# Four conditioned layers: gated FFN, LoRA experts, bias experts, sign-weight experts

A Trainium2 kernel in raw Bass, and a series of changes to it. Each change is traced through the code, then its result is given.

The kernel takes 64 blocks of 32 rows by 512 features through four layers, in four groups of four 128-row tiles, with the activations kept in `x_all`. In each layer a block conditioning step fills chunks in `cT`, `cS`, `xs` or PSUM banks, and a feed-forward or expert step then updates `x_all`. The tensor engine does matmuls and transposes into the eight banks of `ps`; the scalar and vector engines evacuate the banks and, with the Pool engine, split values into high and low F32R parts and compute softmax routing. The sync, scalar and Pool queues issue the DMAs. Each engine has its own instruction stream, and explicit semaphores counted per group and per chunk order every hand-over and every reuse of a buffer or bank.

## The inputs

The reference program's inputs, by name, type and shape:

~~~text
x: float32 [64, 32, 512]
cond_128: float32 [64, 128]
fside_S_0: float32 [32]
L0_cond_W0: float32 [128, 128]
L0_cond_b0: float32 [128]
L0_cond_W1: float32 [128, 128]
L0_cond_b1: float32 [128]
L0_cond_W2: float32 [128, 8]
L0_cond_b2: float32 [8]
L0_cond_weight: float32 [8, 32, 32, 1]
L0_cond_bias_k: float32 [8, 32]
L0_ffn_W_gate: float16 [1792, 512]
L0_ffn_W_up: float16 [1792, 512]
L0_ffn_W_down: float16 [512, 1792]
L1_cond_weight: float32 [32, 8, 9]
L1_cond_c_weight: float32 [32, 128]
L1_ffn_W_base: float32 [512, 512]
L1_ffn_b_base: float32 [512]
L1_ffn_W_router: float32 [8, 512]
L1_ffn_A_stack: float32 [8, 16, 512]
L1_ffn_B_stack: float32 [8, 512, 16]
L2_cond_W0: float32 [128, 128]
L2_cond_b0: float32 [128]
L2_cond_W1: float32 [128, 128]
L2_cond_b1: float32 [128]
L2_cond_W2: float32 [128, 8]
L2_cond_b2: float32 [8]
L2_cond_weight: float32 [8, 32, 32, 1]
L2_cond_bias_k: float32 [8, 32]
L2_ffn_router_weight: float32 [64, 512]
L2_ffn_router_bias: float32 [64]
L2_ffn_expert_bias: float32 [64, 512]
L3_cond_W0: float32 [128, 128]
L3_cond_b0: float32 [128]
L3_cond_W1: float32 [128, 128]
L3_cond_b1: float32 [128]
L3_cond_W2: float32 [128, 8]
L3_cond_b2: float32 [8]
L3_cond_weight: float32 [8, 32, 32, 1]
L3_cond_bias_k: float32 [8, 32]
L3_ffn_weight: float32 [512, 512]
L3_ffn_bias: float32 [512]
L3_ffn_gate_w: float32 [8, 512]
L3_ffn_in_channel_scale: float32 [8, 512]
L3_ffn_out_channel_scale: float32 [8, 512]
~~~

## The kernel

This version passes the check below. Parts that the changes do not touch are left out, as marked.

~~~python
from contextlib import ExitStack
import concourse.bass as bass
from concourse import mybir
F32 = mybir.dt.float32
F32R = mybir.dt.float32r
ALU = mybir.AluOpType
ACT = mybir.ActivationFunctionType
AX = mybir.AxisListType.X
P = 128
D = 512
S = D // P
ROWS = 32
NB = 64
TB = P // ROWS
NT = NB // TB
GT = 4
G = NT // GT
GB = GT * TB
TOK = GT * P
K = 8
HID = 128
FF = 1792
M = FF // P
E1, RANK, TOP1 = 8, 16, 2
LORA_SCALE = 32.0 / RANK
AR = E1 * RANK + E1
E2 = 64
LOWEST = -3.0e38
E3 = 8
NPAD = 96
QUAD = 32
TAPS, PAD = 9, 4
CB = 3
DT, CG = 4, 8
Q = ROWS // CG
WIN = 64
ds = bass.ds
def build(nc, A, out):
    ctx = ExitStack()
    with ctx:
        def sb(name, shape, dt=F32):
            return ctx.enter_context(nc.sbuf_tensor(name, shape, dt))
        def sem(name):
            return ctx.enter_context(nc.semaphore(name))
        def views(t, *widths):
            at, out = 0, []
            for w in widths:
                out.append(t[:, at:at + w])
                at += w
            return out
# ... lines 51 to 53 left out
        with ExitStack() as first:
            cS = [first.enter_context(nc.sbuf_tensor(f"cS{n}", [P, GT, D], F32)) for n in range(2)]
        c_hi = sb("c_hi", [P, S, TOK], F32R)
        c_lo = sb("c_lo", [P, S, TOK], F32R)
        with ExitStack() as first:
            def sb0(name, dt):
                return first.enter_context(nc.sbuf_tensor(name, [P, 2, TOK], dt))
            silu, hff, h_hi, h_lo = sb0("silu", F32), sb0("hff", F32), sb0("h_hi", F32R), sb0("h_lo", F32R)
        with ExitStack() as first:
            cS += [first.enter_context(nc.sbuf_tensor(f"cS{n}", [P, GT, D], F32)) for n in (2, 3)]
# ... lines 64 to 71 left out
        with ExitStack() as early:
            pack_d = early.enter_context(nc.sbuf_tensor("pack_d", [P, 3 * HID + 3 * K], F32))
            h1 = early.enter_context(nc.sbuf_tensor("h1", [P, 3, NB], F32))
            h2 = early.enter_context(nc.sbuf_tensor("h2", [P, 3, NB], F32))
            att_m = early.enter_context(nc.sbuf_tensor("att_m", [NB, 3, NT * K], F32))
            strip2 = early.enter_context(nc.sbuf_tensor("strip2", [NB, TB, ROWS], F32))
            place2 = early.enter_context(nc.sbuf_tensor("place2", [NB, G, TB], F32))
            strip_sum = early.enter_context(nc.sbuf_tensor("strip_sum", [NB, 2, GT], F32))
            group_sum = early.enter_context(nc.sbuf_tensor("group_sum", [NB, 3, G], F32))
        net_w1, net_w2 = views(pack_d, 3 * HID, 3 * K)
        stg = sb("stg", [P, Q, GB, WIN + 2])
        pack_b = sb("pack_b", [NB, 3 * K + P + NT * K + ROWS])
        b2, selrep, jmask, fside = views(pack_b, 3 * K, P, NT * K, ROWS)
        pack_c = sb("pack_c", [P, 3 * K * ROWS + 3 * ROWS + TB + P + ROWS])
        wk, kbias, bmask, ident, cwT = views(pack_c, 3 * K * ROWS, 3 * ROWS, TB, P, ROWS)
        wk = wk.rearrange("p (i k o) -> p i k o", i=3, k=K)
        att = sb("att", [NB, 3, K])
        att_bc = sb("att_bc", [P, 3, NT * K])
        attT = sb("attT", [P, 3, NB])
        btab = sb("btab", [NB, 4, ROWS])
        st0 = sb("st0", [NB, 2, 3])
        wconv = sb("wconv", [P, Q, 2, S, CG])
        biasN = sb("biasN", [P, 4 * NT])[:, 0:NT]
# ... lines 95 to 99 left out
        with ExitStack() as first:
            wl0 = first.enter_context(nc.sbuf_tensor("wl0", [P, M, 2 * S * P + D], F32R))
# ... lines 102 to 106 left out
        with ExitStack() as first:
            def sb1(name, shape):
                return first.enter_context(nc.sbuf_tensor(name, shape, F32))
# ... lines 110 to 134 left out
        y_dram = nc.dram_tensor("y_dram", (2, NB, ROWS * S, WIN), F32).ap()
        w_dram = nc.dram_tensor("w_dram", (ROWS, S, CB * P), F32).ap()
        x_dram = nc.dram_tensor("x_dram", (NB * ROWS, D), F32).ap()
        bias_dram = nc.dram_tensor("bias_dram", (NB, 4, ROWS), F32).ap()
        ps = ctx.enter_context(nc.psum_tensor("ps", [P, 8, 512], F32))
        def bank(i):
            return ps[:, i, :]
        def halves(g):
            return (c_hi_odd, c_lo_odd) if g % 2 else (c_hi, c_lo)
# ... lines 144 to 146 left out
        def bias_of(l, g):
            return bias_odd if l == 3 and g % 2 else bias_bc[:]
        def bias_ready(l, g):
            if l < 3:
                return s_bias_bc[l], 16 * (g + 1)
            return (s_bias3_odd if g % 2 else s_bias3_even), 16 * (g // 2 + 1)
        early_x = stg[:].rearrange("p q b n -> p (q b n)")
        def xT(g):
            if g < 2:
                return early_x[:, g * GT * D:(g + 1) * GT * D].rearrange("p (b n) -> p b n", b=TB)
            return xs[:] if g == 2 else osc[:]
        def blk_of(l, g):
            return blk_odd if l == 3 and g % 2 else blk
        exps3, shares3 = [bank(4)[:, n * P:n * P + GT * E3].rearrange("p (j e) -> p j e", e=E3) for n in (2, 3)]
        def cT3(g):
            return xs if g % 2 else cT
# ... lines 163 to 194 left out
        s_bias_dram = sem("s_bias_dram")
        s_dve_step = sem("s_dve_step")
        s_pool_step = sem("s_pool_step")
        s_staged = [sem(f"s_staged{i}") for i in range(2)]
        s_bias_bc = [sem(f"s_bias_bc{i}") for i in range(2)]
        s_blk = [sem(f"s_blk{i}") for i in range(4)]
        s_cond_mm = [sem(f"s_cond_mm{i}") for i in range(4)]
        s_cT = [sem(f"s_cT{i}") for i in range(4)]
        s_product = [sem(f"s_product{i}") for i in range(4)]
        s_x_new = [sem(f"s_x_new{i}") for i in range(4)]
        s_c_hi = sem("s_c_hi")
        s_c_lo_pool = sem("s_c_lo_pool")
        s_c_lo_dve = sem("s_c_lo_dve")
# ... lines 208 to 233 left out
        s_x_dram = [sem(f"s_x_dram{g}") for g in range(G)]
        s_xT = [sem(f"s_xT{g}") for g in range(G)]
        s_cS = sem("s_cS")
        s_c_turned = sem("s_c_turned")
        s_lgT2 = sem("s_lgT2")
        s_logits2 = sem("s_logits2")
        s_cS_scaled = sem("s_cS_scaled")
        s_cS_added = [sem(f"s_cS_added{g}") for g in range(G)]
        s_rcat_zero = sem("s_rcat_zero")
        s_router3 = sem("s_router3")
        s_lgT3 = sem("s_lgT3")
        s_logits3 = sem("s_logits3")
        s_shifted3 = sem("s_shifted3")
# ... lines 247 to 262 left out
        COND = {0: 0, 2: 1, 3: 2}
        UPPER = [4, 5, 6, 7]
        ORDER3 = (3, 0, 1, 2)
        MIXED2 = 4 * (G - 1) + 4 * G
        LOADS23 = 16 * 8
        POOL_LOWS, DVE_LOWS = (0, 1), (2, 3)
        LOWS = (0, 2, 3, 1)
        def chunk_of(t, s):
            return bank(4 + s) if s in DVE_LOWS else t[:, s]
        def low_written(g, s, by_pool, by_dve):
            return (by_dve, 2 * g + DVE_LOWS.index(s) + 1) if s in DVE_LOWS else (by_pool, 2 * g + s + 1)
        def order2(g):
            return tuple((max(g - 1, 0) + n) % GT for n in range(GT))
        def base2(g):
            return GT if g == 0 else 0
        def experts_bank(g, j):
            return bank((5, 6, 7, g)[j])
        def cT2(g):
            return cS[G - 1] if g == 0 else cT
        HALVES = (slice(0, D // 2), slice(D // 2, D))
        STG = 16 * Q * DT
        WLOADS = 16 * 2 * CB * Q
        LOADS1 = 16 * 10
        @block.sync
        def _(sp):
# ... lines 288 to 290 left out
            sp.dma_start(pack_d[:], A["pack_d"]).then_inc(s_pack_d, 16)
            sp.dma_start(pack_c[:], A["pack_c"]).then_inc(s_pack_c, 16)
            sp.dma_start(xs[:], xd[:, 0:GT, :]).then_inc(s_staged[0], 16)
            def bias(l, g):
                if l == 3 and g == 0:
# ... lines 296 to 323 left out
            def spill(g):
                sp.wait_ge(s_x_new[1], GT * (g + 1))
                dst = x_dram[g * TOK:(g + 1) * TOK].rearrange("(j p) n -> p j n", p=P)
                sp.dma_start(dst, x_all[:, g * GT:(g + 1) * GT, :]).then_inc(s_x_dram[g], 16)
# ... lines 328 to 401 left out
        def _(pool):
            pool.memset(wconv[:], 0.0).then_inc(s_wconv_zero, 1)
            def weights(m0, m1):
                for m in range(m0, m1):
                    pool.dma_start(wl0[:, m, :], A["wl0"][m]).then_inc(s_slice[m], 16)
            chain = [0]
            def step(ins):
                chain[0] += 1
                ins.then_inc(s_pool_step, 1)
                pool.wait_ge(s_pool_step, chain[0])
# ... lines 412 to 418 left out
            def split_c(g):
                for s in POOL_LOWS:
                    pool.wait_ge(s_c_hi, S * g + s + 1)
                    pool.tensor_tensor(c_lo[:, s], cT[:, s], c_hi[:, s].bitcast(F32), ALU.subtract).then_inc(s_c_lo_pool, 1)
            def block_diagonal(l, g):
                if l == 3 and g > 0:
                    if g > 1:
                        pool.wait_ge(s_cond_mm[l], (g - 1) * S)
                elif not isinstance(g, int) or g > 0:
                    pool.wait_ge(s_cond_mm[l], g * S)
                elif l > 0:
                    pool.wait_ge(s_cond_mm[0], G * S)
                dst = blk_of(l, g)
                pool.tensor_tensor(dst[:].rearrange("p j (b o) -> p j b o", b=TB),
                                   agg[:, COND[l], ds(g * GT, GT)].unsqueeze(2).broadcast_to([P, GT, TB, ROWS]),
                                   bmask.unsqueeze(1).unsqueeze(3).broadcast_to([P, GT, TB, ROWS]),
                                   ALU.mult).then_inc(s_blk[l], 1)
            built = [0]
            def mask(o, a, b, op):
                built[0] += 1
                pool.tensor_tensor(o, a, b, op).then_inc(s_masks2, 1)
                pool.wait_ge(s_masks2, built[0])
# ... lines 441 to 468 left out
            for n, (dt, at) in enumerate(((0, 1), (DT - 1, WIN))):
                pool.memset(stg[dt * ROWS:(dt + 1) * ROWS, :, :, at:at + 1], 0.0).then_inc(s_pad, 1)
                pool.wait_ge(s_pad, n + 1)
            def part(g):
                pool.wait_ge(s_x_new[0], GT * (g + 1))
                for j in range(g * GT, (g + 1) * GT):
                    if j >= 2:
                        pool.wait_ge(s_y[j % 2], 16 * (j // 2))
                    pool.tensor_copy(halves_x[:, j % 2],
                                     x_all[:, j, :].rearrange("p (s c h) -> p h s c", s=S, h=2)).then_inc(s_parted, 1)
            for g in range(1, G):
                block_diagonal(0, g)
                split_c(g)
                part(g - 1)
            def base_bias(g):
                for j in range(g * GT, (g + 1) * GT):
                    pool.tensor_tensor(x_all[:, j, :], x_all[:, j, :], bbase[:], ALU.add).then_inc(s_base_bias, 1)
            pool.wait_ge(s_weights1, LOADS1)
            pool.wait_ge(s_parted, NT - GT)
# ... lines 488 to 505 left out
            def add_scaled(g):
                pool.wait_ge(s_x_new[2], GT * (g + 1))
                pool.wait_ge(s_cS_scaled, GT * (g + 1))
                pool.dma_start(x_all[:, g * GT:(g + 1) * GT, :], cS[g][:], accum_op=ALU.add).then_inc(s_cS_added[g], 16)
# ... lines 510 to 518 left out
            def bias_3(g):
                pool.wait_ge(s_cond_mm[3], S * (g + 1))
                pool.dma_start(x_all[:, g * GT:(g + 1) * GT, :], A["bias3"].unsqueeze(1).broadcast_to([P, GT, D]),
                               accum_op=ALU.add).then_inc(s_bias3[g], 16)
# ... lines 523 to 544 left out
        def _(pe):
            def mm(o, l, r, start=True, stop=True):
                return pe.matmul(o, l, r, start=start, stop=stop)
            def cols(j):
                return slice(j * P, (j + 1) * P)
# ... lines 550 to 556 left out
            for i in range(3):
                pe.wait_ge(s_gelu, 3 + i + 1)
                mm(bank(6)[0:NB, i * K:(i + 1) * K], h2[:, i], net_w2[:, i * K:(i + 1) * K]).then_inc(s_mlp, 1)
            pe.wait_ge(s_set, 2)
            for n in range(5):
                mm(bank(7)[:, 0:P], ones[:], ones[:])
            pe.wait_ge(s_att, 7)
            mm(bank(3)[:, 0:NT * K], selrep, att_m[:, 0]).then_inc(s_att_spread, 1)
            pe.wait_ge(s_pack_c, 16)
            pe.transpose(bank(0)[:, 0:NB], att_m[:, 0], ident[0:NB, 0:NB]).then_inc(s_att_turned, 1)
            pe.wait_ge(s_att, 9)
            mm(bank(2)[:, 0:NT * K], strip2[:].rearrange("b c o -> b (c o)"), att_m[:, 1])
            mm(bank(2)[:, NT * K:2 * NT * K], selrep, att_m[:, 2]).then_inc(s_att_spread, 1)
            for i in (1, 2):
                ins = pe.transpose(bank(1)[:, (i - 1) * NB:i * NB], att_m[:, i], ident[0:NB, 0:NB])
            ins.then_inc(s_att_turned, 1)
            pe.wait_ge(s_terms, 1)
            mm(bank(0), ones[:], terms).then_inc(s_bias0, 1)
            def nothing():
                pass
            def cond_chunk(l, g, s, b):
                for j in range(GT):
                    x = x_all[:, g * GT + j, cols(s)] if l == 3 else xs[:, j, cols(s)]
                    ins = mm(bank(b)[:, cols(j)], x, blk_of(l, g)[:, j])
                ins.then_inc(s_cond_mm[l], 1)
            def cond(l, g, banks, before):
                if l == 3:
                    pe.wait_ge(s_cS_added[g], 16)
                else:
                    pe.wait_ge(s_staged[l], 16 * (g + 1))
                pe.wait_ge(s_blk[l], g + 1)
                for s, b in enumerate(banks):
                    before[s]()
                    cond_chunk(l, g, s, b)
            def gate_up(g, m):
                n = g * M + m
                pe.wait_ge(s_slice[m], 16)
                if m >= 2:
                    pe.wait_ge(s_h, n - 1)
                b = 4 + 2 * (m % 2)
                def product(u, c, s):
                    first, last = s == 0 and c is c_hi, s == (LOWS[-1] if m == 0 else S - 1) and c is c_lo
                    ins = mm(bank(b + u), wl0[:, m, cols(u * S + s)], c[:, s], first, last)
                    if last:
                        ins.then_inc((s_gate, s_up)[u], 1)
                if m == 0:
                    for s in range(S):
                        pe.wait_ge(s_c_hi, S * g + s + 1)
                        product(0, c_hi, s)
                        if s == 0:
                            pe.wait_ge(s_cT[0], S * g + 2)
                        product(1, c_hi, s)
                    for s in LOWS:
                        pe.wait_ge(*low_written(g, s, s_c_lo_pool, s_c_lo_dve))
                        product(0, c_lo, s)
                    for s in LOWS:
                        product(1, c_lo, s)
                    return
                for u in range(2):
                    for s in range(S):
                        product(u, c_hi, s)
                        product(u, c_lo, s)
            def down(g, m):
                pe.wait_ge(s_h_lo, g * M + m + 1)
                w = wl0[:, m, 2 * S * P:2 * S * P + D]
                for j in range(GT):
                    mm(bank(j), h_hi[:, m % 2, cols(j)], w, start=m == 0, stop=False)
                    ins = mm(bank(j), h_lo[:, m % 2, cols(j)], w, start=False, stop=m == M - 1)
                    if m == M - 1:
                        ins.then_inc(s_product[0], 1)
            def conv(g, q):
                if q == 0:
                    pe.wait_ge(s_staged[1], STG * (g + 1))
                for h in range(2):
                    ins = mm(bank(4 + q)[h * WIN:(h + 1) * WIN].rearrange("p (b a) -> p b a", a=ROWS),
                             wconv[:, q].rearrange("p t r o -> p (t r o)"),
                             stg[:, q, :, 1 + h * ROWS:1 + (h + 1) * ROWS])
                ins.then_inc(s_cond_mm[1], 1)
            def layer0(g, more):
                for m in range(M):
                    gate_up(g, m)
                    if m >= 1 and (more or m < M - 1):
                        down(g, m - 1)
                pe.wait_ge(s_h, g * M + M - 1)
                if more:
                    cond(0, g + 1, UPPER, [nothing, nothing, lambda: pe.wait_ge(s_h, g * M + M), nothing])
                else:
                    pe.wait_ge(s_wconv, WLOADS)
                    conv(0, 0)
                    conv(0, 1)
                    down(g, M - 2)
                    pe.wait_ge(s_h, g * M + M)
                    conv(0, 2)
                    conv(0, 3)
                down(g, M - 1)
            pe.wait_ge(s_staged[0], 16)
            for ready, js in ((s_blk_half, (0, 1)), (s_blk[0], (2, 3))):
                pe.wait_ge(ready, 1)
                for s in range(S):
                    for j in js:
                        ins = mm(bank(4 + s)[:, cols(j)], xs[:, j, cols(s)], blk[:, j])
                    if 3 in js:
                        ins.then_inc(s_cond_mm[0], 1)
            pe.wait_ge(s_attT, 2)
            for l, i in COND.items():
# ... lines 662 to 677 left out
            def base(g, js, chunks=range(S)):
                for j in js:
                    for s in chunks:
                        mm(bank(j), cT[:, s, cols(j)], wbase[:, s], s == 0, False)
            def turn_hm(g, b):
                for j in range(GT):
                    ins = pe.transpose(bank(b)[:, cols(j)], hm[:, j], ident)
                ins.then_inc(s_hm_turned, 1)
# ... lines 686 to 689 left out
            def layer1(g):
# ... lines 691 to 698 left out
                lora_a_router(g + 1)
                pe.wait_ge(s_x_new[1], GT * (g + 1))
            def mix_rows(g, places):
                for n in places:
                    j = order2(g)[n]
                    at = slice(j * ROWS, (j + 1) * ROWS)
                    if g == 1:
                        pe.wait_ge(s_x_new[1], GT * (G - 1) + j + 1)
                    if g >= 2 and n == GT - 1:
                        pe.wait_ge(s_x_new[2], GT * (g - 1))
                    for b in range(TB):
                        ins = mm(bank(base2(g) + j)[b * ROWS:(b + 1) * ROWS], agg[at, 1, g * GT + b], xT(g)[at, b])
                    ins.then_inc(s_cond_mm[2], 1)
            def turn_c(g, places=range(GT)):
                for n in places:
                    j = order2(g)[n]
                    pe.wait_ge(s_cS, GT * g + n + 1)
                    for s in range(S):
                        ins = pe.transpose(bank(base2(g) + j)[:, cols(s)], cS[g][:, j, cols(s)], ident)
                    ins.then_inc(s_c_turned, 1)
            def router2(g):
                pe.wait_ge(s_cT[2], GT * (g + 1))
                for s in range(S):
                    c = cT2(g)[:, s].rearrange("p (a h n) -> p h a n", a=2, h=2)
                    for h in range(2):
                        ins = mm(bank(4)[h * E2:(h + 1) * E2, 0:2 * P], wr2[:, s, 0:E2], c[:, h], s == 0, s == S - 1)
                ins.then_inc(s_router2, 1)
            def turn_logits2(g):
                pe.wait_ge(s_lgT2, g + 1)
                for a in range(2):
                    ins = pe.transpose(bank(4)[:, (2 + a) * P:(3 + a) * P], lgT2[:, cols(a)], ident)
                ins.then_inc(s_logits2, 1)
            def turn_weights(g):
                pe.wait_ge(s_wcat, g + 1)
                for a in range(2):
                    ins = pe.transpose(bank(4)[:, cols(a)], wcat[:, 2 * a:2 * a + 2].rearrange("p j e -> p (j e)"), ident)
                ins.then_inc(s_wcat_turned, 1)
            def experts2(g, a):
                pe.wait_ge(s_wT2, g + 1)
                for h in range(2):
                    e = slice(h * E2, (h + 1) * E2)
                    mm(experts_bank(g, 2 * a + h), wT2[e, cols(a)], eb2[e]).then_inc(s_product[2], 1)
# ... lines 741 to 763 left out
            def layer2(g):
                if g:
                    turn_c(g + 1, (0, 1, 2))
                    turn_weights(g)
                    turn_c(g + 1, (3,))
                    experts2(g, 0)
                pe.wait_ge(s_cT[2], GT * (g + 1) + 1)
                experts2(g, 1)
                router2(g + 1)
                if g + 2 < G:
                    pe.wait_ge(s_xT[g + 2], 16 * GT)
                    mix_rows(g + 2, (0, 1, 2))
                turn_logits2(g + 1)
                if g + 2 < G:
                    mix_rows(g + 2, (3,))
            def last2(g):
                pe.wait_ge(s_cS_added[0], 16)
                pe.wait_ge(s_blk[3], 1)
                for s in ORDER3:
                    if s == ORDER3[-1]:
                        pe.wait_ge(s_x_new[2], GT * g)
                    cond_chunk(3, 0, s, s)
                turn_weights(g)
                experts2(g, 0)
                pe.wait_ge(s_cT[3], 1)
                experts2(g, 1)
                router3(0)
            def router3(g):
                pe.wait_ge(s_cT[3], S * (g + 1))
                for s in range(S):
                    for j in range(GT):
                        ins = mm(bank(4)[j * QUAD:(j + 1) * QUAD, 0:P], wr3[:, s, 0:QUAD], cT3(g)[:, s, cols(j)],
                                 s == 0, s == S - 1)
                ins.then_inc(s_router3, 1)
            def turn_logits3(g):
                pe.wait_ge(s_lgT3, g + 1)
                pe.transpose(bank(4)[:, P:2 * P], lgT, ident).then_inc(s_logits3, 1)
            def sign_product(g, j, chunks=range(S)):
                hi, lo = halves(g)
                if chunks[0] == 0:
                    pe.wait_ge(s_osc, GT * g + j + 1)
                passes = [(part, s) for s in chunks for part in (hi, lo)]
                if j == 0:
                    passes = [(hi, s) for s in chunks] + [(lo, s) for s in LOWS]
                for part, s in passes:
                    if j == 0 and part is hi:
                        pe.wait_ge(s_scaled_hi, S * g + s + 1)
                    if j == 0 and part is lo:
                        pe.wait_ge(*low_written(g, s, s_scaled_lo_pool, s_scaled_lo_dve))
                    first, last = s == 0 and part is hi, s == (S - 1 if j else LOWS[-1]) and part is lo
                    ins = mm(bank(j), part[:, s, cols(j)], sgn[:, s], first, last)
                if last:
                    ins.then_inc(s_product[3], 1)
            def turn_routing(g):
                pe.wait_ge(s_rcat, g + 1)
                for j in range(GT):
                    ins = pe.transpose(bank(5)[:, cols(j)], rcat[:, j], ident)
                ins.then_inc(s_rcat_turned, 1)
            def in_scales(g):
                pe.wait_ge(s_wT3, g + 1)
                for s in range(S):
                    mm(bank(4 + s), in_w[:, cols(s)], wT[:]).then_inc(s_in_scale, 1)
            def out_scales(g, js=range(GT)):
                for j in js:
                    if g == 0:
                        pe.wait_ge(s_cT[3], S + j + 1)
                    if g:
                        pe.wait_ge(s_rescaled, GT * (g - 1) + j + 1)
                    mm(bank(j), wT[:, cols(j)], out_w[:]).then_inc(s_out_scale, 1)
            def cond3(g, second):
                free = [(lambda s=s: pe.wait_ge(s_scaled, S * (g - 1) + s + 1)) for s in POOL_LOWS]
                free += [(lambda s=s: pe.wait_ge(s_scaled_lo_dve, 2 * (g - 1) + s + 1)) for s in range(2)]
                cond(3, g, UPPER, [free[0], free[1], lambda: (second(), free[2]()), free[3]])
# ... lines 837 to 844 left out
            pe.wait_ge(s_cS_added[1], 16)
            pe.wait_ge(s_blk[3], 2)
            for s in range(S):
                if s == S - 1:
                    pe.wait_ge(s_x_new[2], NT)
                cond_chunk(3, 1, s, s)
                if s == 0:
                    turn_logits3(0)
            turn_routing(0)
            pe.wait_ge(s_w_hi, 3)
            pe.wait_ge(s_w_lo, 2)
            pe.wait_ge(s_wT3, 1)
            out_scales(0, (0,))
            in_scales(0)
            out_scales(0, (1, 2))
            for g in range(G - 1):
                sign_product(g, 0)
                if g == 0:
                    out_scales(0, (3,))
                sign_product(g, 1, (0,))
                router3(g + 1)
                sign_product(g, 1, (1, 2))
                turn_logits3(g + 1)
                sign_product(g, 1, (3,))
                sign_product(g, 2)
                turn_routing(g + 1)
                sign_product(g, 3, (0, 1))
                in_scales(g + 1)
                if g + 2 == G:
                    out_scales(g + 1, (0,))
                sign_product(g, 3, (2, 3))
                out_scales(g + 1, (0, 1, 2) if g + 2 < G else (1, 2))
                if g + 2 < G:
                    cond3(g + 2, lambda: out_scales(g + 1, (3,)))
                else:
                    sign_product(g + 1, 0)
                    out_scales(g + 1, (3,))
            for j in range(1, GT - 1):
# ... lines 883 to 891 left out
        def _(act):
            def copy(o, i):
                return act.activation(o, i, ACT.Copy)
            act.dma_start(pack_b[:], A["pack_b"]).then_inc(s_pack_b, 16)
# ... lines 896 to 898 left out
            for n, dst in enumerate((h1, h2)):
                for i in range(3):
                    at = 3 * n + i
                    act.wait_ge(s_mlp, at + 1)
                    act.activation(dst[:, i], bank(at)[:, 0:NB], ACT.Gelu, bias=net_b[:, at:at + 1]).then_inc(s_gelu, 1)
            act.wait_ge(s_att, 3)
            act.activation(att[:], att[:], ACT.Exp).then_inc(s_aexp, 1)
            act.wait_ge(s_att_turned, 1)
            copy(attT[:, 0], bank(0)[:, 0:NB]).then_inc(s_attT, 1)
            act.wait_ge(s_att_turned, 2)
            copy(attT[:, 1:3].rearrange("p i n -> p (i n)"), bank(1)[:, 0:2 * NB]).then_inc(s_attT, 1)
            act.activation(scrap[:], scrap[:], ACT.Silu)
            act.wait_ge(s_bias0, 1)
            copy(bias_bc[:], bank(0)).then_inc(s_bias_bc[0], 16)
            copy(att_bc[:, 1:3].rearrange("p i n -> p (i n)"), bank(2)[:, 0:2 * NT * K]).then_inc(s_att_bc, 1)
            act.wait_ge(s_mix0, 3)
            copy(att_bc[:, 0], bank(3)[:, 0:NT * K]).then_inc(s_att_bc, 1)
            def split_c(g):
                for s in range(S):
                    act.wait_ge(s_cT[0], S * g + s + 1)
                    copy(c_hi[:, s], chunk_of(cT, s)).then_inc(s_c_hi, 1)
            def layer0(g, more):
                for m in range(M):
                    n = g * M + m
                    act.wait_ge(s_gate, n + 1)
                    act.activation(silu[:, m % 2], bank(4 + 2 * (m % 2)), ACT.Silu).then_inc(s_silu, 1)
                    act.wait_ge(s_h, n + 1)
                    copy(h_hi[:, m % 2], hff[:, m % 2]).then_inc(s_h_hi, 1)
                if more:
                    split_c(g + 1)
            split_c(0)
            act.wait_ge(s_bias_mm, 1)
            copy(btab[:].rearrange("b l o -> b (l o)"), bank(1)[0:NB, 0:4 * ROWS]).then_inc(s_btab, 1)
            copy(biasN, bank(1)[:, P:P + NT]).then_inc(s_biasN, 1)
            with act.Fori(0, G - 1) as g:
                layer0(g, True)
            layer0(G - 1, False)
            def exp(s_ready, s_done, g, width):
                act.wait_ge(s_ready, g + 1)
                act.activation(ex[:, :, 0:width], lg[:, :, 0:width], ACT.Exp).then_inc(s_done, 1)
            for g in range(G):
                exp(s_shifted1, s_exp1, g, E1)
                act.wait_ge(s_hm_turned, g + 1)
                copy(hmT[:], bank(4 if g < G - 1 else 3)).then_inc(s_hmT, 1)
                if g == 2:
                    act.wait_ge(s_weights23, LOADS23)
                    act.wait_ge(s_product[0], G * GT)
                    for dst, src in ((in_w, inc3), (out_w, outc3)):
                        copy(dst[:], src[:]).then_inc(s_w_hi, 1)
                    act.activation(sgn[:], wsg[:], ACT.Sign).then_inc(s_w_hi, 1)
            def rows_out(g, places):
                for n in places:
                    j = order2(g)[n]
                    act.wait_ge(s_cond_mm[2], GT * g + n + 1)
                    act.activation(cS[g][:, j], bank(base2(g) + j), ACT.Identity,
                                   bias=biasN[:, g * GT + j:g * GT + j + 1]).then_inc(s_cS, 1)
            def layer2(g):
                act.wait_ge(s_router2, g + 1)
                act.activation(lgT2[:], bank(4)[:, 0:2 * P], ACT.Identity, bias=rbT).then_inc(s_lgT2, 1)
                if 0 < g < G - 1:
                    rows_out(g + 1, (0, 1))
                exp(s_shifted2, s_exp2, g, E2)
                if 0 < g < G - 1:
                    rows_out(g + 1, (2, 3))
                act.wait_ge(s_wcat_turned, g + 1)
                copy(wT2[:], bank(4)[:, 0:2 * P]).then_inc(s_wT2, 1)
                if g == 0:
                    rows_out(1, range(GT))
                act.wait_ge(s_share, g + 1)
                act.wait_ge(s_c_turned, GT * (g + 1))
                for j in range(GT):
                    act.activation(cS[g][:, j], cS[g][:, j], ACT.Copy, scale=stat[:, 3, j:j + 1]).then_inc(s_cS_scaled, 1)
            act.wait_ge(s_biasN, 1)
            rows_out(0, range(GT))
            for g in range(G):
                layer2(g)
            for g in range(G):
                act.wait_ge(s_router3, g + 1)
                copy(lgT, bank(4)[:, 0:P]).then_inc(s_lgT3, 1)
                act.wait_ge(s_shifted3, g + 1)
                act.activation(exps3, lg[:, :, 0:E3], ACT.Exp).then_inc(s_exp3, 1)
                act.wait_ge(s_rcat_turned, g + 1)
                copy(wT[:], bank(5)).then_inc(s_wT3, 1)
                def high(n):
                    act.wait_ge(s_scaled, S * g + n + 1)
                    if g == 1 and n == 0:
                        act.wait_ge(s_cS_added[2], 16)
                    copy(halves(g)[0][:, n], chunk_of(cT3(g), n)).then_inc(s_scaled_hi, 1)
                def out_scale(j):
                    act.wait_ge(s_out_scale, GT * g + j + 1)
                    copy(osc[:, j], bank(j)).then_inc(s_osc, 1)
                if g == 0:
                    out_scale(0)
                high(0)
                if g == G - 1:
                    out_scale(0)
                for n in range(1, S):
                    high(n)
                for j in range(0 if 0 < g < G - 1 else 1, GT):
                    out_scale(j)
        @block.vector
        def _(dve):
            def tt(o, a, b, op):
                return dve.tensor_tensor(o, a, b, op)
            dve.memset(scrap[:], 0.0).then_inc(s_set, 1)
# ... lines 1004 to 1006 left out
            dve.wait_ge(s_mlp, 9)
            tt(flat, bank(6)[0:NB, 0:3 * K], b2, ALU.add).then_inc(s_att, 1)
            dve.wait_ge(s_att, 1)
            dve.tensor_reduce(st0[:, 0], att[:], AX, ALU.max).then_inc(s_att, 1)
# ... lines 1011 to 1028 left out
            for n in range(2):
# ... lines 1030 to 1034 left out
                dve.wait_ge(s_mix0, 2 * n + 1)
                dve.tensor_reduce(agg[:, 0, js], prod0[:, js].rearrange("p j k o -> p j o k"), AX, ALU.add).then_inc(s_mix0, 1)
                dve.wait_ge(s_mix0, 2 * n + 2)
                half = [P, GT // 2, TB, ROWS]
                tt(blk[:, js].rearrange("p j (b o) -> p j b o", b=TB), agg[:, 0, js].unsqueeze(2).broadcast_to(half),
                   bmask.unsqueeze(1).unsqueeze(3).broadcast_to(half), ALU.mult).then_inc(s_blk_half if n == 0 else s_blk[0], 1)
            def cond(l, g, banks):
                dve.wait_ge(*bias_ready(l, g))
                for s in range(S):
                    dve.wait_ge(s_cond_mm[l], S * g + s + 1)
                    tt(chunk_of(cT, s), bank(banks[s]), bias_bc[:], ALU.add).then_inc(s_cT[l], 1)
            def cond1(g):
                def turn(q):
                    dve.wait_ge(s_cond_mm[1], Q * g + q + 1)
                    if q >= 2:
                        dve.wait_ge(s_cT[1], Q * g + q - 1)
                    dve.transpose(tr[:, q % 2], bank(4 + q)).then_inc(s_turned1, 1)
                def add(q):
                    dve.wait_ge(s_turned1, Q * g + q + 1)
                    t = tr[:, q % 2].rearrange("p (b s o) -> p s b o", s=S, o=CG)
                    v = bias_bc[:].rearrange("p (b o) -> p b o", o=ROWS)[:, :, q * CG:(q + 1) * CG]
                    o = cT[:].rearrange("p s (b o) -> p s b o", o=ROWS)[:, :, :, q * CG:(q + 1) * CG]
                    tt(o, t, v.unsqueeze(1).broadcast_to([P, S, GB, CG]), ALU.add).then_inc(s_cT[1], 1)
                dve.wait_ge(s_bias_bc[1], 16 * (g + 1))
                for two in ((0, 1), (2, 3)):
                    for q in two:
                        turn(q)
                    for q in two:
                        add(q)
            def residual(l, g, js=range(GT)):
                for j in js:
                    dve.wait_ge(s_product[l], GT * g + j + 1)
                    xt = x_all[:, ds(g * GT + j, 1), :]
                    tt(xt, xt, bank(j).unsqueeze(1), ALU.add).then_inc(s_x_new[l], 1)
            def split_c(g):
                for s in DVE_LOWS:
                    dve.wait_ge(s_c_hi, S * g + s + 1)
                    tt(c_lo[:, s], chunk_of(cT, s), c_hi[:, s].bitcast(F32), ALU.subtract).then_inc(s_c_lo_dve, 1)
            def layer0(g, more):
                for m in range(M):
                    n = g * M + m
                    dve.wait_ge(s_silu, n + 1)
                    dve.wait_ge(s_up, n + 1)
                    tt(hff[:, m % 2], silu[:, m % 2], bank(5 + 2 * (m % 2)), ALU.mult).then_inc(s_h, 1)
                    dve.wait_ge(s_h_hi, n + 1)
                    tt(h_lo[:, m % 2], hff[:, m % 2], h_hi[:, m % 2].bitcast(F32), ALU.subtract).then_inc(s_h_lo, 1)
                if more:
                    cond(0, g + 1, UPPER)
                    split_c(g + 1)
                else:
                    cond1(0)
                dve.wait_ge(s_x, 16)
                residual(0, g)
            cond(0, 0, UPPER)
            split_c(0)
            dve.wait_ge(s_btab, 1)
            tt(btab[:, 1], btab[:, 1], fside, ALU.add).then_inc(s_btab, 1)
            with dve.Fori(0, G - 1) as g:
                layer0(g, True)
            layer0(G - 1, False)
            def bc(v, n):
                return v.unsqueeze(2).broadcast_to([P, GT, n])
            def alone():
                dve.memset(scrap[:], 0.0)
# ... lines 1099 to 1138 left out
            with dve.Fori(0, G - 1) as g:
                route1(g)
                cond1(g + 1)
                dve.wait_ge(s_base_bias, GT * (g + 1))
                residual(1, g)
            def store_c(g):
                for n, j in enumerate(order2(g)):
                    dve.wait_ge(s_c_turned, GT * g + n + 1)
                    dve.tensor_copy(cT2(g)[:, :, j * P:(j + 1) * P],
                                    bank(base2(g) + j).rearrange("p (s n) -> p s n", s=S)).then_inc(s_cT[2], 1)
            route1(G - 1)
            store_c(0)
            def route2(g):
# ... lines 1152 to 1168 left out
                link(dve.tensor_reduce(stat[:, 1], ex[:], AX, ALU.add))
                link(dve.reciprocal(stat[:, 2], stat[:, 1]))
                dve.wait_ge(s_wcat, g + 1)
                tt(stat[:, 3], tsum, stat[:, 2], ALU.mult).then_inc(s_share, 1)
                assert link.count[0] == PER2
            def final2(g):
                for j in range(GT):
                    dve.wait_ge(s_product[2], GT * g + j + 1)
                    xt = x_all[:, g * GT + j, :]
                    dve.scalar_tensor_tensor(xt, experts_bank(g, j), stat[:, 2, j:j + 1], xt, ALU.mult,
                                             ALU.add).then_inc(s_x_new[2], 1)
            def cond3(g, chunks, first=0):
                dve.wait_ge(*bias_ready(3, g))
                for n, (s, b) in enumerate(chunks, first):
                    dve.wait_ge(s_cond_mm[3], S * g + n + 1)
                    tt(cT3(g)[:, s], bank(b), bias_of(3, g), ALU.add).then_inc(s_cT[3], 1)
            for g in range(G):
                route2(g)
# ... lines 1187 to 1256 left out
def kernel(**inputs):
# ... lines 1258 to 1261 left out
    def cols(a):
        return a.reshape(*a.shape[:-1], P, S).swapaxes(-1, -2).reshape(a.shape)
    def rows(a):
        return a.reshape(P, S, a.shape[-1])
    def everywhere(a):
        return np.broadcast_to(a, (P, *a.shape))
    conds = ("L0_cond_", "L2_cond_", "L3_cond_")
    def nets(what):
        return [v[c + what] for c in conds]
    def padded(a, n):
        o = np.zeros((*a.shape[:-1], n), a.dtype)
        o[..., :a.shape[-1]] = a
        return o
    b2 = np.broadcast_to(np.concatenate([v[c + "b2"] for c in conds]), (NB, 3 * K))
    wk = np.stack([np.tile(v[c + "weight"][..., 0].transpose(2, 0, 1), (TB, 1, 1)) for c in conds], 1)
    kbias = np.stack([np.tile(v[c + "bias_k"], (NT, 1)) for c in conds], 1)
# ... lines 1278 to 1291 left out
    def four(a):
        o = np.zeros((4, P // 4, a.shape[1]), a.dtype)
        o[:, :a.shape[0]] = a
        return o.reshape(P, -1)
    gu = np.stack([v["L0_ffn_W_gate"], v["L0_ffn_W_up"]])
    gu = gu.reshape(2, M, P, P, S).transpose(1, 3, 0, 4, 2).reshape(M, P, 2 * S * P)
    dn = cols(np.ascontiguousarray(v["L0_ffn_W_down"].T)).reshape(M, P, D)
    def beside(*parts):
        return np.concatenate([a.reshape(a.shape[0], -1) for a in parts], 1)
    a_r = np.concatenate([v["L1_ffn_A_stack"].reshape(E1 * RANK, D), v["L1_ffn_W_router"]])
    host = {
        "x": cols(v["x"].reshape(NB * ROWS, D)),
        "pack_a": beside(v["cond_128"].T, *nets("W0"), *nets("b0"), *nets("b1")),
        "pack_d": beside(*nets("W1"), *nets("W2")),
        "pack_b": beside(b2, selrep, jmask, np.broadcast_to(v["fside_S_0"], (NB, ROWS))),
        "pack_c": beside(wk, kbias, bmask, np.eye(P, dtype=np.float32), v["L1_cond_c_weight"].T),
        "bbase": everywhere(cols(v["L1_ffn_b_base"])), "wl0": np.concatenate([gu, dn], 2),
        "wconv": wconv.reshape(P, CB, P), "wbase": cols(rows(v["L1_ffn_W_base"].T)), "war": rows(a_r.T),
        "wlb": cols(v["L1_ffn_B_stack"].transpose(0, 2, 1).reshape(E1 * RANK, D)),
        "wr2": padded(rows(v["L2_ffn_router_weight"].T), NPAD), "rb2": everywhere(v["L2_ffn_router_bias"]),
        "eb2": np.tile(cols(v["L2_ffn_expert_bias"]), (2, 1)),
        "wr3": padded(rows(v["L3_ffn_gate_w"].T), NPAD),
# ... lines 1314 to 1318 left out
    for name, a in host.items():
        a = np.ascontiguousarray(a)
        arrays["in_" + name] = a
        aps[name] = nc.dram_tensor("in_" + name, a.shape, mybir.dt.from_np(a.dtype), kind="ExternalInput").ap()
    out = nc.dram_tensor("out_x", (NB * ROWS, D), F32, kind="ExternalOutput").ap()
# ... lines 1324 to 1328 left out
~~~

## The check

Each version is built for the chip and then run in the instruction-level simulator with its race detector on. The run must end, and the outputs must be finite and agree with the reference within bounds. A version can fail by a data race (a PSUM bank conflict among them), a semaphore race, a deadlock, NaN or inf, wrong values, a read of memory that it has not written, or a refusal by the build. The simulator fills memory that was never written with NaN and refuses most reads of bytes that still belong to an earlier tile.

## Change 1, to the kernel above

~~~diff
--- before.py
+++ after.py
@@ -990,11 +990,12 @@
                 if g == 0:
                     out_scale(0)
                 high(0)
-                if g == G - 1:
+                high(1)
+                if g > 0:
                     out_scale(0)
-                for n in range(1, S):
-                    high(n)
-                for j in range(0 if 0 < g < G - 1 else 1, GT):
+                high(2)
+                high(3)
+                for j in range(1, GT):
                     out_scale(j)
         @block.vector
         def _(dve):
@@ -1042,7 +1043,7 @@
                 dve.wait_ge(*bias_ready(l, g))
                 for s in range(S):
                     dve.wait_ge(s_cond_mm[l], S * g + s + 1)
-                    tt(chunk_of(cT, s), bank(banks[s]), bias_bc[:], ALU.add).then_inc(s_cT[l], 1)
+                    tt(cT[:, s], bank(banks[s]), bias_bc[:], ALU.add).then_inc(s_cT[l], 1)
             def cond1(g):
                 def turn(q):
                     dve.wait_ge(s_cond_mm[1], Q * g + q + 1)
~~~

The change makes the scalar engine run `out_scale(0)` between `high(1)` and `high(2)` for every group after the first, and makes the vector engine's `cond` write every chunk to `cT[:, s]`. Two things are to be checked: whether `out_scale(0)`'s wait on `s_out_scale` can be met before `high(2)` and `high(3)` run, and whether both `split_c` readers of `chunk_of(cT, s)` find the biased sum there.

`out_scale(0)` waits for `s_out_scale` at `GT * g + 1`, which the tensor engine's `out_scales(g, ...)` raises. For groups 1 to 3 that call itself waits on `s_rescaled` at `GT * (g - 1) + j + 1`, a count of the group before. The tensor engine's first wait for this group's `s_scaled_hi` stands in `sign_product(g, 0)`, which it issues after `out_scales(g, ...)` has begun with tile 0. No wait printed on that path asks for `high(2)` or `high(3)`, so the printed lines show no circle here.

`cond` now stores the biased sums of chunks 2 and 3 in `cT[:, 2]` and `cT[:, 3]`. `chunk_of(cT, s)` returns `bank(4 + s)` for `s` in `DVE_LOWS = (2, 3)`. The scalar `copy(c_hi[:, s], chunk_of(cT, s))` and the vector subtraction into `c_lo[:, s]` therefore both read banks 6 and 7, which hold the conditioning matmuls' sums without `bias_bc`.

The waits on `s_cT[0]` pass, but the addition they count wrote other bytes. In all four groups, 256 of the 512 features enter gate and up without their bias: finite, wrong values.

Verdict: it gives wrong values.

Result: the version gave wrong values.

~~~text
output 0 (64, 32, 512): relative error 6.323e-02 (under 2e-2 is asked for); farthest at (46, 24, 295): -1945.8045654296875 for -2227.558837890625
~~~

## Change 2, to the kernel above

~~~diff
--- before.py
+++ after.py
@@ -856,24 +856,23 @@
             pe.wait_ge(s_wT3, 1)
             out_scales(0, (0,))
             in_scales(0)
-            out_scales(0, (1, 2))
+            out_scales(0, (1, 2, 3))
+            pe.wait_ge(s_scaled, 1)
+            router3(1)
             for g in range(G - 1):
                 sign_product(g, 0)
-                if g == 0:
-                    out_scales(0, (3,))
-                sign_product(g, 1, (0,))
-                router3(g + 1)
-                sign_product(g, 1, (1, 2))
+                if g:
+                    router3(g + 1)
+                sign_product(g, 1, (0, 1))
                 turn_logits3(g + 1)
-                sign_product(g, 1, (3,))
-                sign_product(g, 2)
+                sign_product(g, 1, (2, 3))
+                sign_product(g, 2, (0, 1, 2))
                 turn_routing(g + 1)
+                sign_product(g, 2, (3,))
                 sign_product(g, 3, (0, 1))
                 in_scales(g + 1)
-                if g + 2 == G:
-                    out_scales(g + 1, (0,))
                 sign_product(g, 3, (2, 3))
-                out_scales(g + 1, (0, 1, 2) if g + 2 < G else (1, 2))
+                out_scales(g + 1, (0, 1, 2))
                 if g + 2 < G:
                     cond3(g + 2, lambda: out_scales(g + 1, (3,)))
                 else:
@@ -916,7 +915,7 @@
             def split_c(g):
                 for s in range(S):
                     act.wait_ge(s_cT[0], S * g + s + 1)
-                    copy(c_hi[:, s], chunk_of(cT, s)).then_inc(s_c_hi, 1)
+                    copy(c_hi[:, s], cT[:, s]).then_inc(s_c_hi, 1)
             def layer0(g, more):
                 for m in range(M):
                     n = g * M + m
@@ -983,7 +982,7 @@
                     act.wait_ge(s_scaled, S * g + n + 1)
                     if g == 1 and n == 0:
                         act.wait_ge(s_cS_added[2], 16)
-                    copy(halves(g)[0][:, n], chunk_of(cT3(g), n)).then_inc(s_scaled_hi, 1)
+                    copy(halves(g)[0][:, n], cT3(g)[:, n]).then_inc(s_scaled_hi, 1)
                 def out_scale(j):
                     act.wait_ge(s_out_scale, GT * g + j + 1)
                     copy(osc[:, j], bank(j)).then_inc(s_osc, 1)
~~~

The change moves `router3`, `out_scales` and `turn_routing` among the tensor engine's sign products, and makes the scalar engine's high copies read `cT[:, s]` and `cT3(g)[:, n]` for all chunks. Two things are to be checked: whether those slices hold the finished chunk for every `s` when the copies read them, and whether `router3(1)` writes `bank(4)` only after its `in_scales(0)` result is consumed.

On the vector engine `cond(0, 0, UPPER)` writes `chunk_of(cT, s)`: `cT[:, 0]` and `cT[:, 1]` for the first two chunks, `bank(6)` and `bank(7)` for `s` in `DVE_LOWS = (2, 3)`. Each addition raises `s_cT[0]` by one. The scalar engine's `split_c(0)` waits for `s + 1` and now copies `cT[:, s]`.

At `s = 2` the wait for 3 is met by the addition that wrote `bank(6)`. `cT[:, 2]` is not its destination, and `cond1`, which fills all four slices, stands later in the vector queue, after the loop over groups. The copy into `c_hi[:, 2]` reads a part of `cT` that has not been written. In layer 3 `cond3` writes `cT3(g)[:, s]` for every `s`, so those later copies read written memory; where the scaled chunks land is in lines left out.

`in_scales(0)` fills banks 4 to 7, and `router3(1)` follows `pe.wait_ge(s_scaled, 1)`. That is the count on which `high(0)` takes chunk 0, and `cond3` guards reuse of bank 4 with the same formula, `S * (g - 1) + s + 1`. This place holds, but layer 0 has already failed.

Verdict: it reads memory that it has not written, or goes out of bounds.

Result: the version read memory that it had not written, or went out of bounds.

~~~text
RuntimeError: Attempt to read data for sbuf tensor cT (id: 8) accessed memory that's uninitialized
~~~

## Change 3, to the kernel above

~~~diff
--- before.py
+++ after.py
@@ -237,6 +237,7 @@
         s_c_turned = sem("s_c_turned")
         s_lgT2 = sem("s_lgT2")
         s_logits2 = sem("s_logits2")
+        s_cT_last = sem("s_cT_last")
         s_cS_scaled = sem("s_cS_scaled")
         s_cS_added = [sem(f"s_cS_added{g}") for g in range(G)]
         s_rcat_zero = sem("s_rcat_zero")
@@ -275,6 +276,11 @@
             return tuple((max(g - 1, 0) + n) % GT for n in range(GT))
         def base2(g):
             return GT if g == 0 else 0
+        UPDATES2 = (3, 0, 1, 2)
+        def dve_places(g):
+            return GT if g < 2 else GT - 1
+        def stored(g):
+            return sum(dve_places(n) for n in range(g))
         def experts_bank(g, j):
             return bank((5, 6, 7, g)[j])
         def cT2(g):
@@ -705,7 +711,7 @@
                     if g == 1:
                         pe.wait_ge(s_x_new[1], GT * (G - 1) + j + 1)
                     if g >= 2 and n == GT - 1:
-                        pe.wait_ge(s_x_new[2], GT * (g - 1))
+                        pe.wait_ge(s_x_new[2], GT * (g - 2) + 1)
                     for b in range(TB):
                         ins = mm(bank(base2(g) + j)[b * ROWS:(b + 1) * ROWS], agg[at, 1, g * GT + b], xT(g)[at, b])
                     ins.then_inc(s_cond_mm[2], 1)
@@ -717,7 +723,9 @@
                         ins = pe.transpose(bank(base2(g) + j)[:, cols(s)], cS[g][:, j, cols(s)], ident)
                     ins.then_inc(s_c_turned, 1)
             def router2(g):
-                pe.wait_ge(s_cT[2], GT * (g + 1))
+                pe.wait_ge(s_cT[2], stored(g + 1))
+                if g >= 2:
+                    pe.wait_ge(s_cT_last, g - 1)
                 for s in range(S):
                     c = cT2(g)[:, s].rearrange("p (a h n) -> p h a n", a=2, h=2)
                     for h in range(2):
@@ -767,15 +775,13 @@
                     turn_weights(g)
                     turn_c(g + 1, (3,))
                     experts2(g, 0)
-                pe.wait_ge(s_cT[2], GT * (g + 1) + 1)
+                pe.wait_ge(s_cT[2], stored(g + 1) + 1)
                 experts2(g, 1)
                 router2(g + 1)
                 if g + 2 < G:
                     pe.wait_ge(s_xT[g + 2], 16 * GT)
-                    mix_rows(g + 2, (0, 1, 2))
+                    mix_rows(g + 2, range(GT))
                 turn_logits2(g + 1)
-                if g + 2 < G:
-                    mix_rows(g + 2, (3,))
             def last2(g):
                 pe.wait_ge(s_cS_added[0], 16)
                 pe.wait_ge(s_blk[3], 1)
@@ -952,6 +958,11 @@
                     act.wait_ge(s_cond_mm[2], GT * g + n + 1)
                     act.activation(cS[g][:, j], bank(base2(g) + j), ACT.Identity,
                                    bias=biasN[:, g * GT + j:g * GT + j + 1]).then_inc(s_cS, 1)
+            def store_last(g):
+                j = order2(g)[GT - 1]
+                act.wait_ge(s_c_turned, GT * (g + 1))
+                copy(cT2(g)[:, :, j * P:(j + 1) * P],
+                     bank(base2(g) + j).rearrange("p (s n) -> p s n", s=S)).then_inc(s_cT_last, 1)
             def layer2(g):
                 act.wait_ge(s_router2, g + 1)
                 act.activation(lgT2[:], bank(4)[:, 0:2 * P], ACT.Identity, bias=rbT).then_inc(s_lgT2, 1)
@@ -964,6 +975,8 @@
                 copy(wT2[:], bank(4)[:, 0:2 * P]).then_inc(s_wT2, 1)
                 if g == 0:
                     rows_out(1, range(GT))
+                elif g + 1 < G:
+                    store_last(g + 1)
                 act.wait_ge(s_share, g + 1)
                 act.wait_ge(s_c_turned, GT * (g + 1))
                 for j in range(GT):
@@ -1142,7 +1155,7 @@
                 dve.wait_ge(s_base_bias, GT * (g + 1))
                 residual(1, g)
             def store_c(g):
-                for n, j in enumerate(order2(g)):
+                for n, j in enumerate(order2(g)[:dve_places(g)]):
                     dve.wait_ge(s_c_turned, GT * g + n + 1)
                     dve.tensor_copy(cT2(g)[:, :, j * P:(j + 1) * P],
                                     bank(base2(g) + j).rearrange("p (s n) -> p s n", s=S)).then_inc(s_cT[2], 1)
@@ -1172,7 +1185,7 @@
                 tt(stat[:, 3], tsum, stat[:, 2], ALU.mult).then_inc(s_share, 1)
                 assert link.count[0] == PER2
             def final2(g):
-                for j in range(GT):
+                for j in UPDATES2:
                     dve.wait_ge(s_product[2], GT * g + j + 1)
                     xt = x_all[:, g * GT + j, :]
                     dve.scalar_tensor_tensor(xt, experts_bank(g, j), stat[:, 2, j:j + 1], xt, ALU.mult,
~~~

The change gives the last `cT` store of groups 2 and 3 to the scalar engine, reorders `final2` by `UPDATES2`, and issues all of `mix_rows` before `turn_logits2`. Two things are to be checked: whether `s_x_new[2]` at `GT * (g - 2) + 1` proves that the bank `mix_rows` overwrites was read, and whether `stored` and `s_cT_last` together cover every store that `router2` needs.

`experts_bank(g, 3)` is `bank(g)`, and the last entry of `order2(g)` is tile `g - 2` for groups 2 and 3. The last place of `mix_rows(g)` therefore overwrites `bank(g - 2)`, which held tile 3 of group `g - 2`. `UPDATES2 = (3, 0, 1, 2)` makes `final2(g - 2)` read that bank first. The Trainium skill's page "PSUM — Partial Sum Buffer" states that the vector queue is strict FIFO, so `GT * (g - 2) + 1`, that is 1 or 5, proves the read. `final2` needs `s_product[2]` from `experts2`, issued before `mix_rows`, so the earlier wait closes no circle there.

`dve_places` gives 4, 4, 3, 3, so `stored(g + 1)` is 4, 8, 11, 14 for the four groups. `store_last` runs for groups 2 and 3 and brings `s_cT_last` to 1 and 2, exactly `g - 1`. Together the two waits cover four stores per group.

`store_last(g + 1)` sits behind `act.wait_ge(s_router2, g + 1)`, so `router2(g)` has finished with `cT`. Its source bank is next written by `mix_rows(3)` for group 2 and by the `cond_chunk` calls of `last2` for group 3, both issued after `router2(g + 1)` has waited for `s_cT_last`.

Verdict: it passes the check.

Result: the version passed the check.

## Change 4, on top of change 3

~~~diff
--- before.py
+++ after.py
@@ -34,6 +34,7 @@
 DT, CG = 4, 8
 Q = ROWS // CG
 WIN = 64
+WIDE = 2 * P - ROWS
 ds = bass.ds
 def build(nc, A, out):
     ctx = ExitStack()
@@ -85,6 +86,7 @@
         pack_c = sb("pack_c", [P, 3 * K * ROWS + 3 * ROWS + TB + P + ROWS])
         wk, kbias, bmask, ident, cwT = views(pack_c, 3 * K * ROWS, 3 * ROWS, TB, P, ROWS)
         wk = wk.rearrange("p (i k o) -> p i k o", i=3, k=K)
+        ident_wide = sb("ident_wide", [P, WIDE])
         att = sb("att", [NB, 3, K])
         att_bc = sb("att_bc", [P, 3, NT * K])
         attT = sb("attT", [P, 3, NB])
@@ -198,6 +200,10 @@
         s_staged = [sem(f"s_staged{i}") for i in range(2)]
         s_bias_bc = [sem(f"s_bias_bc{i}") for i in range(2)]
         s_blk = [sem(f"s_blk{i}") for i in range(4)]
+        s_wide = sem("s_wide")
+        s_mixed0 = sem("s_mixed0")
+        s_rows0_act = sem("s_rows0_act")
+        s_rows0_dve = sem("s_rows0_dve")
         s_cond_mm = [sem(f"s_cond_mm{i}") for i in range(4)]
         s_cT = [sem(f"s_cT{i}") for i in range(4)]
         s_product = [sem(f"s_product{i}") for i in range(4)]
@@ -267,6 +273,7 @@
         MIXED2 = 4 * (G - 1) + 4 * G
         LOADS23 = 16 * 8
         POOL_LOWS, DVE_LOWS = (0, 1), (2, 3)
+        ACT_ROWS, DVE_ROWS = (0, 1), (2, 3)
         LOWS = (0, 2, 3, 1)
         def chunk_of(t, s):
             return bank(4 + s) if s in DVE_LOWS else t[:, s]
@@ -482,8 +489,13 @@
                         pool.wait_ge(s_y[j % 2], 16 * (j // 2))
                     pool.tensor_copy(halves_x[:, j % 2],
                                      x_all[:, j, :].rearrange("p (s c h) -> p h s c", s=S, h=2)).then_inc(s_parted, 1)
+            def weights_of(g):
+                pool.wait_ge(s_cond_mm[0], g * S)
+                pool.tensor_copy(blk[:, :, 0:ROWS], agg[:, 0, g * GT:(g + 1) * GT]).then_inc(s_blk[0], 1)
+            pool.tensor_copy(ident_wide[:, 0:P], ident).then_inc(s_wide, 1)
+            pool.tensor_copy(ident_wide[:, P:WIDE], ident[:, 0:WIDE - P]).then_inc(s_wide, 1)
             for g in range(1, G):
-                block_diagonal(0, g)
+                weights_of(g)
                 split_c(g)
                 part(g - 1)
             def base_bias(g):
@@ -578,8 +590,6 @@
             ins.then_inc(s_att_turned, 1)
             pe.wait_ge(s_terms, 1)
             mm(bank(0), ones[:], terms).then_inc(s_bias0, 1)
-            def nothing():
-                pass
             def cond_chunk(l, g, s, b):
                 for j in range(GT):
                     x = x_all[:, g * GT + j, cols(s)] if l == 3 else xs[:, j, cols(s)]
@@ -622,14 +632,33 @@
                     for s in range(S):
                         product(u, c_hi, s)
                         product(u, c_lo, s)
-            def down(g, m):
+            def down(g, m, js=range(GT)):
                 pe.wait_ge(s_h_lo, g * M + m + 1)
                 w = wl0[:, m, 2 * S * P:2 * S * P + D]
-                for j in range(GT):
+                for j in js:
                     mm(bank(j), h_hi[:, m % 2, cols(j)], w, start=m == 0, stop=False)
                     ins = mm(bank(j), h_lo[:, m % 2, cols(j)], w, start=False, stop=m == M - 1)
                     if m == M - 1:
                         ins.then_inc(s_product[0], 1)
+            def ready_to_mix(g):
+                pe.wait_ge(s_staged[0], 16 * (g + 1))
+                pe.wait_ge(s_blk[0], g + 1)
+                pe.wait_ge(s_h, g * M)
+            def mix_first(g):
+                for j in range(GT):
+                    for b in range(TB):
+                        at, to = slice(b * ROWS, (b + 1) * ROWS), (b + j) % TB
+                        ins = mm(bank(4 + j)[to * ROWS:(to + 1) * ROWS], blk[at, j, 0:ROWS], xs[at, j])
+                ins.then_inc(s_mixed0, 1)
+            def turn_first(g):
+                pe.wait_ge(s_wide, 2)
+                pe.wait_ge(s_rows0_act, len(ACT_ROWS) * g)
+                pe.wait_ge(s_rows0_dve, len(DVE_ROWS) * g)
+                for s in range(S):
+                    for j in range(GT):
+                        ins = pe.transpose(bank(4 + s)[:, cols(j)], xs[:, j, cols(s)],
+                                           ident_wide[:, j * ROWS:j * ROWS + P])
+                    ins.then_inc(s_cond_mm[0], 1)
             def conv(g, q):
                 if q == 0:
                     pe.wait_ge(s_staged[1], STG * (g + 1))
@@ -641,12 +670,18 @@
             def layer0(g, more):
                 for m in range(M):
                     gate_up(g, m)
-                    if m >= 1 and (more or m < M - 1):
+                    if 1 <= m < M - 1:
                         down(g, m - 1)
-                pe.wait_ge(s_h, g * M + M - 1)
                 if more:
-                    cond(0, g + 1, UPPER, [nothing, nothing, lambda: pe.wait_ge(s_h, g * M + M), nothing])
+                    down(g, M - 2, (0, 1, 2))
+                    ready_to_mix(g + 1)
+                    down(g, M - 2, (3,))
+                    mix_first(g + 1)
+                    down(g, M - 1, (0, 1, 2))
+                    turn_first(g + 1)
+                    down(g, M - 1, (3,))
                 else:
+                    pe.wait_ge(s_h, g * M + M - 1)
                     pe.wait_ge(s_wconv, WLOADS)
                     conv(0, 0)
                     conv(0, 1)
@@ -654,7 +689,7 @@
                     pe.wait_ge(s_h, g * M + M)
                     conv(0, 2)
                     conv(0, 3)
-                down(g, M - 1)
+                    down(g, M - 1)
             pe.wait_ge(s_staged[0], 16)
             for ready, js in ((s_blk_half, (0, 1)), (s_blk[0], (2, 3))):
                 pe.wait_ge(ready, 1)
@@ -931,6 +966,9 @@
                     act.wait_ge(s_h, n + 1)
                     copy(h_hi[:, m % 2], hff[:, m % 2]).then_inc(s_h_hi, 1)
                 if more:
+                    act.wait_ge(s_mixed0, g + 1)
+                    for j in ACT_ROWS:
+                        copy(xs[:, j], bank(4 + j)).then_inc(s_rows0_act, 1)
                     split_c(g + 1)
             split_c(0)
             act.wait_ge(s_bias_mm, 1)
@@ -1092,6 +1130,9 @@
                     dve.wait_ge(s_h_hi, n + 1)
                     tt(h_lo[:, m % 2], hff[:, m % 2], h_hi[:, m % 2].bitcast(F32), ALU.subtract).then_inc(s_h_lo, 1)
                 if more:
+                    dve.wait_ge(s_mixed0, g + 1)
+                    for j in DVE_ROWS:
+                        dve.tensor_copy(xs[:, j], bank(4 + j)).then_inc(s_rows0_dve, 1)
                     cond(0, g + 1, UPPER)
                     split_c(g + 1)
                 else:
~~~

The change replaces layer 0's later block-diagonal conditioning with `mix_first`, copies of the mixed rows into `xs`, and `turn_first` through a shifted `ident_wide`. Two things are to be checked: whether each shifted identity undoes the rotation by `(b + j) % TB`, and whether `s_h`, `s_mixed0`, `s_rows0_act` and `s_rows0_dve` order every reuse of `xs` and banks 4 to 7.

`mix_first` places block `b` of tile `j` in partition block `(b + j) % TB` of `bank(4 + j)`. `ident_wide` holds a one at row `q % 128` of column `q`, for 224 columns. In `turn_first`, output column `n` of the slice starting at `j * ROWS` selects row `(n + 32 * j) % 128`, so output block `b` takes partition block `(b + j) % TB`. For `j = 3` the slice is columns 96 to 223, inside `WIDE`. The rotation is undone.

`ready_to_mix(g + 1)` waits for `s_h` at `(g + 1) * M`; each of these products waited for `s_silu` and read the up bank, so banks 4 to 7 are free. The Trainium skill's page "TensorE: Matmul & The Clock Gate" states that matmuls complete in program order, so the one `s_mixed0` increment covers all 16 matmuls and their reads of `xs`.

The scalar engine then copies tiles 0 and 1, the vector engine tiles 2 and 3, two counts each. `turn_first(g)` waits for `2 * g` on both semaphores before it reads `xs` and overwrites the banks. Its four increments keep `s_cond_mm[0]` at `S` per group.

Verdict: it passes the check.

Result: the version passed the check.

## Change 5, on top of change 4

~~~diff
--- before.py
+++ after.py
@@ -83,10 +83,10 @@
         stg = sb("stg", [P, Q, GB, WIN + 2])
         pack_b = sb("pack_b", [NB, 3 * K + P + NT * K + ROWS])
         b2, selrep, jmask, fside = views(pack_b, 3 * K, P, NT * K, ROWS)
-        pack_c = sb("pack_c", [P, 3 * K * ROWS + 3 * ROWS + TB + P + ROWS])
-        wk, kbias, bmask, ident, cwT = views(pack_c, 3 * K * ROWS, 3 * ROWS, TB, P, ROWS)
+        pack_c = sb("pack_c", [P, 3 * K * ROWS + 3 * ROWS + TB + WIDE + ROWS])
+        wk, kbias, bmask, ident_wide, cwT = views(pack_c, 3 * K * ROWS, 3 * ROWS, TB, WIDE, ROWS)
+        ident = ident_wide[:, 0:P]
         wk = wk.rearrange("p (i k o) -> p i k o", i=3, k=K)
-        ident_wide = sb("ident_wide", [P, WIDE])
         att = sb("att", [NB, 3, K])
         att_bc = sb("att_bc", [P, 3, NT * K])
         attT = sb("attT", [P, 3, NB])
@@ -200,7 +200,6 @@
         s_staged = [sem(f"s_staged{i}") for i in range(2)]
         s_bias_bc = [sem(f"s_bias_bc{i}") for i in range(2)]
         s_blk = [sem(f"s_blk{i}") for i in range(4)]
-        s_wide = sem("s_wide")
         s_mixed0 = sem("s_mixed0")
         s_rows0_act = sem("s_rows0_act")
         s_rows0_dve = sem("s_rows0_dve")
@@ -492,8 +491,6 @@
             def weights_of(g):
                 pool.wait_ge(s_cond_mm[0], g * S)
                 pool.tensor_copy(blk[:, :, 0:ROWS], agg[:, 0, g * GT:(g + 1) * GT]).then_inc(s_blk[0], 1)
-            pool.tensor_copy(ident_wide[:, 0:P], ident).then_inc(s_wide, 1)
-            pool.tensor_copy(ident_wide[:, P:WIDE], ident[:, 0:WIDE - P]).then_inc(s_wide, 1)
             for g in range(1, G):
                 weights_of(g)
                 split_c(g)
@@ -651,7 +648,6 @@
                         ins = mm(bank(4 + j)[to * ROWS:(to + 1) * ROWS], blk[at, j, 0:ROWS], xs[at, j])
                 ins.then_inc(s_mixed0, 1)
             def turn_first(g):
-                pe.wait_ge(s_wide, 2)
                 pe.wait_ge(s_rows0_act, len(ACT_ROWS) * g)
                 pe.wait_ge(s_rows0_dve, len(DVE_ROWS) * g)
                 for s in range(S):
@@ -1358,7 +1354,7 @@
         "pack_a": beside(v["cond_128"].T, *nets("W0"), *nets("b0"), *nets("b1")),
         "pack_d": beside(*nets("W1"), *nets("W2")),
         "pack_b": beside(b2, selrep, jmask, np.broadcast_to(v["fside_S_0"], (NB, ROWS))),
-        "pack_c": beside(wk, kbias, bmask, np.eye(P, dtype=np.float32), v["L1_cond_c_weight"].T),
+        "pack_c": beside(wk, kbias, bmask, np.tile(np.eye(P, dtype=np.float32), 2)[:, 0:2 * P - P // S], v["L1_cond_c_weight"].T),
         "bbase": everywhere(cols(v["L1_ffn_b_base"])), "wl0": np.concatenate([gu, dn], 2),
         "wconv": wconv.reshape(P, CB, P), "wbase": cols(rows(v["L1_ffn_W_base"].T)), "war": rows(a_r.T),
         "wlb": cols(v["L1_ffn_B_stack"].transpose(0, 2, 1).reshape(E1 * RANK, D)),
~~~

The change loads `ident_wide` from the host as part of `pack_c`, makes `ident` its first `P` columns, and removes the two Pool copies and `s_wide`. Two things are to be checked: whether the host's `pack_c` columns match the widths and order given to `views`, and whether `turn_first` is ordered after the `pack_c` load by a wait other than `s_wide`.

`views` cuts `pack_c` into 768 columns for `wk`, 96 for `kbias`, 4 for `bmask`, 224 for `ident_wide` and 32 for `cwT`. The host's `beside` joins its parts in that order. Its identity part is `np.tile(np.eye(P, dtype=np.float32), 2)[:, 0:2 * P - P // S]`: with `P = 128` and `S = 4` it keeps 224 columns, which equals `WIDE`. Column `q` has its one at row `q % 128`, and the first 128 columns are the plain identity that `ident` names. The widths, the order and the contents agree, and `cwT` begins 96 columns later on both sides.

The load raises `s_pack_c` by 16. The tensor engine executes `pe.wait_ge(s_pack_c, 16)` before its first transpose with `ident`, ahead of the layer 0 code that calls `turn_first`. The Trainium skill's page "DMA: Bandwidth & Descriptors" states that the full 16 means all data has landed. One wait earlier in the same instruction stream therefore covers every later read of `ident_wide`. The two Pool copies, the semaphore and its only printed wait leave together, so no wait is left without its increments.

Verdict: it passes the check.

Result: the version passed the check.
